# A change to a kernel

A Trainium2 kernel in raw Bass. Each change is traced through the code before it is run; then its result is given, and at the end why.

## The inputs

From the reference program:

~~~python
kernel_name = 'mk_prb_d2_jaxref_r8_2739e7'
~~~

The reference program's inputs, by name, type and shape:

~~~text
L0_attn_hidden_states: float32 [4, 512, 256]
L0_attn_w_qkv: float32 [768, 256]
L0_attn_b_qkv: float32 [768]
L0_attn_w_out: float32 [256, 256]
L0_attn_b_out: float32 [256]
L0_ffn_gate_weight: float32 [16, 256]
L0_ffn_w_gate: float32 [16, 256, 176]
L0_ffn_w_up: float32 [16, 256, 176]
L0_ffn_w_down: float32 [16, 176, 256]
L0_ffn_ws_gate: float32 [256, 352]
L0_ffn_ws_up: float32 [256, 352]
L0_ffn_ws_down: float32 [352, 256]
L1_attn_w_qkv: float32 [384, 256]
L1_attn_b_qkv: float32 [384]
L1_attn_w_out: float32 [256, 256]
L1_attn_b_out: float32 [256]
L1_ffn_W1: float32 [7, 256, 256]
L1_ffn_Wg: float32 [7, 256, 256]
L1_ffn_W2: float32 [7, 256, 256]
L1_ffn_Ws1: float32 [256, 256]
L1_ffn_Wsg: float32 [256, 256]
L1_ffn_Ws2: float32 [256, 256]
L1_ffn_gate_w: float32 [256, 7]
L1_ffn_gate_b: float32 [7]
L1_ffn_biases: float32 [7]
~~~

## The kernel

This version passes the check below. Parts that the changes do not touch are left out, as marked.

~~~python
import concourse.bass as bass
from concourse import mybir
from contextlib import ExitStack
P = 128
B, S, H = 4, 512, 256
T = B * S
TT = T // P
KH = H // P
QT = S // P
E0, TOP0, F0, FS0 = 16, 4, 176, 352
E1, TOP1, F1 = 7, 3, 256
NE, TOP, F = (E0, E1), (TOP0, TOP1), (F0, F1)
NPAIR = tuple(-(-(T * k // P + e - 1) // 2) for e, k in zip(NE, TOP))
PAD = 4 * P
ROWS = tuple(-(-2 * n * P // PAD) * PAD for n in NPAIR)
# ... lines 16 to 21 left out
NCH1 = (E1 + 1) * KH
NFS0, NFS1 = 3, F1 // P
# ... lines 24 to 33 left out
def program(nc, x_in, aw0_in, aw1_in, ws0_in, moe0_in, moe1_in, pad_in, const_in, bias_in, out):
# ... lines 35 to 37 left out
    with ctx:
# ... lines 39 to 41 left out
        def sem(name):
            return ctx.enter_context(nc.semaphore(name))
# ... lines 44 to 63 left out
        xt_hi = [place(f"xt_hi{l}", c, [P, KH, T], f32r) for l, c in enumerate((xt0, xt1))]
        xt_lo = [place(f"xt_lo{l}", c + 4096, [P, KH, T], f32r) for l, c in enumerate((xt0, xt1))]
        xn = [place(f"xn{l}", c, [P, TT, HX]) for l, c in enumerate((xn0, xn1))]
# ... lines 67 to 70 left out
        def areas(l, cols):
            e, k = NE[l], TOP[l]
            shapes = {"r8": [TT, 8], "m8": [TT, 8], "i8": [TT, 8], "fi": [TT, k], "oh": [TT, k, e], "mask": [TT, e],
                      "tmp": [TT, k, e], "scan0": [25, e], "scan1": [25, e], "base": [TT, e], "cmpb": [2 * NPAIR[l] * e]}
# ... lines 75 to 83 left out
        w_shared = [[place(f"wsh0_{f}", work0 + 2 * WD * f, [P, 2, WD], f32r) for f in range(NFS0)],
                    [place(f"wsh1_{f}", c, [P, 2, WD], f32r) for f, c in enumerate((xt1 + 8192, on1 + 4104))]]
# ... lines 86 to 91 left out
        xb = [place(f"xb{l}", a, [P, 2, 2, HX]) for l, (a, c) in enumerate(two)]
        xbh = [place(f"xbh{l}", a + 1032, [P, 2, 2 * KH, P], f32r) for l, (a, c) in enumerate(two)]
        xbl = [place(f"xbl{l}", a + 2056, [P, 2, 2 * KH, P], f32r) for l, (a, c) in enumerate(two)]
        sgb = [place(f"sgb{l}", a, [P, 2, F1]) for l, a in enumerate(hidden)]
        hb = [place(f"hb{l}", a + 512, [P, 2, F1]) for l, a in enumerate(hidden)]
        hbh = [place(f"hbh{l}", c, [P, 2, 2 * KH, P], f32r) for l, (a, c) in enumerate(two)]
        hbl = [place(f"hbl{l}", c + 1024, [P, 2, 2 * KH, P], f32r) for l, (a, c) in enumerate(two)]
        yb = [place(f"yb{l}", c + 2048, [P, 2, 2, H]) for l, (a, c) in enumerate(two)]
        yg = [[place(f"yg{l}_{b}", c, [P, TOP[l], QT, H]) for b, c in enumerate(at)] for l, at in
              enumerate(((xt1, xt1 + 8192, on1, M + 15872), [M + TOP[1] * QT * H * b for b in range(B)]))]
        shared = (work0 + 4608, M + 12288)
        hs_hi = [place(f"hs_hi{l}", c, [P, 4, S], f32r) for l, c in enumerate(shared)]
        hs_lo = [place(f"hs_lo{l}", c + 2048, [P, 4, S], f32r) for l, c in enumerate(shared)]
        sgs = [place(f"sgs{l}", c + 4096, [P, 2, S]) for l, c in enumerate(shared)]
        hhs = [place(f"hhs{l}", c + 5120, [P, 2, S]) for l, c in enumerate(shared)]
        psum = ctx.enter_context(nc.psum_tensor("psum", [P, 8, 512], f32))
# ... lines 108 to 110 left out
        before, ones = const[:, CF0:CF0 + P], const[:, CF0 + P:CF0 + 2 * P]
# ... lines 112 to 145 left out
        qk_hi, qk_lo = tr(4, S), tr(4, S)
        v_hi, v_lo = tr(QT, H), tr(QT, H)
        p_hi, p_lo = tr(QT, S), tr(QT, S)
        c_hi, c_lo = tr(KH, S), tr(KH, S)
        vt = tf(KH, S)
        prob = tf(QT, S)
# ... lines 152 to 154 left out
        qc, kc = tr(KH, 3, S), tr(3, S)
        qs = [tr(S) for _ in range(2)]
        km = [tr(R, S) for _ in range(4)]
        mz = tr(QT, P)
        qm_both = place("qm", on1 + 4104, [P, 2, S], f32r)
        qm = [qm_both[:, n, :] for n in range(2)]
        kv = tf(S)
        va = tf(QT, NG * 32)
        pt = [tf(R, S), tf(R, S), place("pt2", M + 32848, [P, R, S])]
        ot = tf(S)
        mx = tf(2, QT * R)
        rec = place("rec", SM + 2560, [P, QT * R, 2])
        lt = [place("lt0", rt0 + 5088, [P, B, S]), work_f1[:, 1536:1536 + T].rearrange("p (b t) -> p b t", b=B)]
        s_x, s_c = [sem(f"s_xin{b}") for b in range(B)], sem("s_c")
        s_lt, s_lx, s_zero, s_nm = (sem(n) for n in ("s_lt", "s_lx", "s_zero", "s_nm"))
        s_raw, s_split, s_wh = sem("s_raw"), sem("s_split"), sem("s_wh")
        s_dve, s_xb, s_ve, s_rt = sem("s_dve"), sem("s_xb"), sem("s_ve"), sem("s_rt")
        s_xn, s_xnT, s_xh, s_xl = sem("s_xn"), sem("s_xnT"), sem("s_xh"), sem("s_xl")
        s_lg, s_ex, s_exd, s_lc = sem("s_lg"), sem("s_ex"), sem("s_exd"), sem("s_lc")
        a_pj, a_hi, a_lo, a_vt, a_vx = sem("a_pj"), sem("a_hi"), sem("a_lo"), sem("a_vt"), sem("a_vx")
        a_vh, a_vl, a_sc, a_m, a_n = sem("a_vh"), sem("a_vl"), sem("a_sc"), sem("a_m"), sem("a_n")
# ... lines 176 to 182 stand in the diff
        w_raw, w_hi, w_pool, w_dve = [sem(f"w_raw{i}") for i in range(3)], sem("w_hi"), sem("w_pool"), sem("w_dve")
        m_raw, m_whi, m_wlo, m_ps = [sem(f"m_raw{i}") for i in range(4)], sem("m_whi"), sem("m_wlo"), sem("m_ps")
        m_xb, m_st = ([sem(f"{n}{i}") for i in range(2)] for n in ("m_xb", "m_st"))
        m_ix, m_tx, m_xh, m_xl = (sem(n) for n in ("m_ix", "m_tx", "m_xh", "m_xl"))
        m_u, m_sg, m_h, m_pad = sem("m_u"), sem("m_sg"), sem("m_h"), sem("m_pad")
        m_th, m_hh, m_hl, m_d, m_y = (sem(n) for n in ("m_th", "m_hh", "m_hl", "m_d", "m_y"))
        m_yg, m_fin = [sem(f"m_yg{b}") for b in range(B)], sem("m_fin")
        def pairs(l, n):
            return n + l * NPAIR[0]
        def pairs_by_two(l, step, n):
            return step * (n + l * (NPAIR[0] // 2))
        def blocks_of(l, j):
            return 1 if l == 0 and j == NPAIR[0] - 1 else 2
        def landed(l, i, n):
            before_it = NPAIR[0] // 2 if l else 0
            short = i == (NPAIR[0] - 1) % 2 and n + before_it >= NPAIR[0] // 2
            return 32 * (n + before_it) - (16 if short else 0)
        def tiles(l, n):
            return n + l * B * NFS0
        def batches(l, n):
            return n + l * B
        def layers(l, n):
            return n + l
        def scattered(l, n):
            return n + l * 16 * TT * TOP0
        def choices(l, n):
            return 2 * (n + l * TOP0)
        def sums(l, b):
            return b if l == 0 else B - 1 + b
        b_pj, b_kv, b_hi, b_lo, b_vt, b_va = (sem(n) for n in ("b_pj", "b_kv", "b_hi", "b_lo", "b_vt", "b_va"))
        b_qd, b_kd, b_sn, b_mx = (sem(n) for n in ("b_qd", "b_kd", "b_sn", "b_mx"))
        b_m1, b_m2, b_mt, b_qm, b_st, b_ex = (sem(n) for n in ("b_m1", "b_m2", "b_mt", "b_qm", "b_st", "b_ex"))
        b_km = sem("b_km")
        b_pv, b_ot, b_ox, b_rc, b_on, b_nt = (sem(n) for n in ("b_pv", "b_ot", "b_ox", "b_rc", "b_on", "b_nt"))
        b_nh, b_nl, b_o, b_y = (sem(n) for n in ("b_nh", "b_nl", "b_o", "b_y"))
# ... lines 218 to 230 left out
                return w[:, 0:WD], w[:, WD:2 * WD]
            return w_shared[1][n - E1 * KH][:, 0, :], w_shared[1][n - E1 * KH][:, 1, :]
        def expert0(e):
            return wexp[0][:, e * WE0:(e + 1) * WE0]
        def xt_bank(layer, b, k):
            return ((0, 2), (3, 0), (6, 7), (4, 5))[b][k] if layer == 1 else 2 * b + k
        def routes(b, s):
            return isinstance(b, int) and b == 0 and s == NG
        def turns(s, following):
            never = QT * R
            return {"maxima": 2, "outputs": 11, "values": 12 if s == NG + 1 else never,
                    "project": 13 if following and NG - 3 <= s < NG else never}
        ring, read = {}, []
        def next_bank(engine, use, reader, value):
            if len(read) >= 3:
                engine.wait_ge(*read[-3])
            ring[use] = psum[:, (len(read) + 1) % 3, :]
            read.append((reader, value))
# ... lines 249 to 254 stand in the diff
                sp.dma_start(x[:, b * QT:(b + 1) * QT, :],
                             x_in[b * S:(b + 1) * S, :].rearrange("(p t) h -> p t h", t=QT)).then_inc(s_x[b], 16)
            sp.dma_start(const[:], const_in).then_inc(s_c, 16)
            sp.dma_start(bias[:], bias_in).then_inc(s_c, 16)
            sp.dma_start(raw0[:], aw0_in).then_inc(s_raw, 16)
            sp.dma_start(ws_raw[:], ws0_in.rearrange("(f p) c -> p f c", p=P)).then_inc(m_ws, 16)
            sp.wait_ge(s_split, SPLIT_A0)
            for l in range(2):
                n = ROWS[l] // PAD
                sp.dma_start(xg[l].rearrange("(n p) h -> n p h", p=PAD),
                             pad_in[l * PAD:(l + 1) * PAD, :].unsqueeze(0).broadcast_to([n, PAD, HX])).then_inc(m_init, 16)
            def load_expert(e):
                if e >= 3:
                    low_ready(sp, e - 3)
                sp.dma_start(stage0[:, e % 3, :], moe0_in[e * P:(e + 1) * P, :]).then_inc(w_raw[e % 3], 16)
            def load_first_pairs(l):
                for j in range(2):
                    sp.dma_start(xb[l][:, j], pair_rows(l, j)).then_inc(m_xb[j], 16)
            def load_results(l, b, k):
                r = k * T + b * S
                sp.dma_start(yg[l][b][:, k], yk[l][r:r + S, :].rearrange("(p t) h -> p t h", t=QT)).then_inc(m_yg[b], 16)
            for e in range(9):
                load_expert(e)
            sp.wait_ge(m_scat, scattered(0, 16 * TT * TOP0))
# ... lines 279 to 281 left out
            low_ready(sp, 13)
            low_ready(sp, E0 - 1)
            sp.wait_ge(m_tx, 11)
            sp.dma_start(raw1[0][:], aw1_in[:, 0:AWA]).then_inc(s_raw, 16)
            sp.dma_start(raw1[1][:], aw1_in[:, AWA:AW1]).then_inc(s_raw, 16)
            sp.wait_ge(s_split, SPLIT_A1)
            for i in range(2):
                sp.wait_ge(m_st[i], landed(0, i, NPAIR[0] // 2))
# ... lines 290 to 292 left out
            def stack_keys(u):
                b, g = u // NG, u % NG
                if g == 0:
                    sp.wait_ge(b_lo, 3 * b + (2 if b else 1))
                if u:
                    sp.wait_ge(b_kd, u * R * 16)
                if u < 4:
                    sp.wait_ge(b_km, u + 3)
                else:
                    sp.wait_ge(b_st, 2 * QT * (u - 3))
                for r in range(R):
                    sp.dma_start(km[u % 4][24 * r:24 * r + 24, r, :].bitcast(f32),
                                 kc[g * HD:(g + 1) * HD].bitcast(f32)).then_inc(b_kd, 16)
            def stack_queries(u):
                b, g = u // NG, u % NG
                if g % 4 == 0:
                    sp.wait_ge(b_lo, 3 * b + (3 if g else 1 if b else 2))
                if u:
                    sp.wait_ge(b_qd, u * 16)
                if u >= 2:
                    sp.wait_ge(b_qm, u - 1)
                else:
                    sp.wait_ge(b_km, u + 1)
                sp.dma_start(qs[u % 2][0:24 * R, :].bitcast(f32),
                             qc[g % 4 * 32:g % 4 * 32 + 32, g // 4].bitcast(f32)).then_inc(b_qd, 16)
            for u in range(B * NG):
                stack_keys(u)
                stack_queries(u)
            def load_weights(n):
                if n >= 4:
                    sp.wait_ge(m_wlo, n - 3)
                sp.dma_start(stage1[:, n % 4, :], moe1_in[n * P:(n + 1) * P, :]).then_inc(m_raw[n % 4], 16)
            for n in range(4):
                load_weights(n)
            sp.wait_ge(m_scat, scattered(1, 16 * TT * TOP1))
            sp.wait_ge(b_nt, 2 * B)
            load_first_pairs(1)
            for n in range(4, NCH1):
                load_weights(n)
            for i in range(2):
                sp.wait_ge(m_st[i], landed(1, i, len(range(i, NPAIR[1], 2))))
# ... lines 334 to 345 stand in the diff
            nc.gpsimd.memset(zero[:, 1:2], -0.5).then_inc(s_zero, 1)
            pool.wait_ge(s_zero, 2)
            def high(o, i):
                return nc.gpsimd.tensor_tensor(o, i, zero[:, 0:1].broadcast_to([P, i.shape[1]]), ALU.add)
            def root(layer, b):
                pool.wait_ge(s_ve, layer * B + b + 1)
                nc.gpsimd.tensor_tensor(rs[:, 2, b * QT:(b + 1) * QT], rs[:, 0, b * QT:(b + 1) * QT],
                                        zero[:, 1:2].broadcast_to([P, QT]), ALU.pow).then_inc(s_rt, 1)
            for b in range(B):
                root(0, b)
            def add_bias(layer, t):
                nc.gpsimd.tensor_tensor(x[:, t, :], x[:, t, :], bo[layer], ALU.add).then_inc(s_xb, 1)
            def dispatch(l, n):
                k, t = n // TT, n % TT
                if n == 0:
                    pool.wait_ge(m_slot, layers(l, 1))
                    pool.wait_ge(m_init, 2 * 16)
                    pool.wait_ge(s_xn, (l + 1) * TT)
                if t == 0:
# ... lines 365 to 368 left out
                    nc.gpsimd.tensor_tensor(column(0), token, choice[:, k:k + 1].broadcast_to([P, TT]), ALU.add).then_inc(m_dc, 1)
# ... lines 370 to 374 left out
            def results(l, j):
                pool.wait_ge(m_ix, pairs(l, j + 1))
                pool.wait_ge(m_y, pairs(l, j + 1))
# ... lines 378 to 380 left out
            def low_down(e):
                w, r = expert0(e), stage0[:, e % 3, :]
                pool.wait_ge(w_hi, e + 1)
                down = slice(WR0 - H, WR0)
# ... lines 385 to 392 left out
            def add_results(b):
                pool.wait_ge(m_yg[b], 16 * (TOP0 + TOP1))
                nc.gpsimd.tensor_tensor(yg[1][b][:, 1], yg[1][b][:, 1], yg[1][b][:, 2], ALU.add).then_inc(m_ps, 1)
# ... lines 396 to 402 left out
            for n in range(TT * TOP0):
# ... lines 404 to 411 left out
            for j in range(NPAIR[0]):
# ... lines 413 to 419 left out
                if j == 18:
                    for i, c in enumerate((slice(0, AWA), slice(AWA, AW1))):
# ... lines 422 to 426 left out
            for b in range(B):
                for g in range(NG):
                    pool.wait_ge(b_mt, b * NG + g + 1)
                    u = b * NG + g - 12
                    if 0 <= u < TT:
                        for i in range(TOP1):
                            dispatch(1, u * TOP1 + i)
            for j in range(NPAIR[1]):
# ... lines 435 to 442 left out
        def _(pe):
# ... lines 444 to 454 left out
            def logits(layer, b, o):
                gate_hi, gate_lo = (w0_hi[2], w0_lo[2]) if layer == 0 else (w1_hi[2], w1_lo[2])
                tok = slice(b * S, (b + 1) * S)
# ... lines 458 to 467 left out
            def to_tokens(bank, y_hi, y_lo, w_hi, w_lo, first, last):
                for t in range(QT):
                    tok = slice(t * P, (t + 1) * P)
# ... lines 471 to 478 left out
            def shared_up(l, j, nf):
                k, f = j // nf, j % nf
                if j >= 2:
                    pe.wait_ge(f_h, tiles(l, j - 1))
                tok = slice(k * S, (k + 1) * S)
                for c in range(2):
                    for i in range(KH):
                        col = slice((c * KH + i) * P, (c * KH + i + 1) * P)
                        ins = mm3(psum[:, 2 * c + j % 2, :], w_shared[l][f][:, 0, col], w_shared[l][f][:, 1, col],
                                  xt_hi[l][:, i, tok], xt_lo[l][:, i, tok], i == 0, i == KH - 1)
                ins.then_inc(f_gu, 1)
            def shared_down(l, j, nf):
                k, f = j // nf, j % nf
                pe.wait_ge(f_lo, tiles(l, j + 1))
                if k >= 1 and f == 0:
                    pe.wait_ge(f_y, batches(l, k))
                to_tokens(6, hs_hi[l][:, j % 4, :], hs_lo[l][:, j % 4, :], w_shared[l][f][:, 0, WC:WD], w_shared[l][f][:, 1, WC:WD],
                          f == 0, f == nf - 1).then_inc(f_dn, 1)
            def pair_t(l, j):
                pe.wait_ge(m_xb[j % 2], pairs_by_two(l, 16, j // 2 + 1))
                if j >= 1:
                    pe.wait_ge(m_xl, pairs(l, j))
# ... lines 501 to 505 left out
            def pair_up(l, j, off):
                width = 2 * F[l]
                pe.wait_ge(m_xl, pairs(l, j + 1))
                if j >= 2:
                    pe.wait_ge(m_h, pairs(l, j - 1))
# ... lines 511 to 519 left out
            def hidden_t(l, j):
                pe.wait_ge(m_h, pairs(l, j + 1))
                if j >= 1:
                    pe.wait_ge(m_hl, pairs(l, j))
# ... lines 524 to 528 left out
            def pair_down(l, j, off):
                pe.wait_ge(m_hl, pairs(l, j + 1))
                if j >= 2:
                    pe.wait_ge(m_y, pairs(l, j - 1))
# ... lines 533 to 535 left out
                    hi, lo = ([q[l][:, j % 2, i * KH + c, :] for c in range(KH)] for q in (hbh, hbl))
                    if l == 0:
                        w = [wexp[0][:, bass.ds(off[i] + a, H)] for a in (WR0 - 2 * H, WE0 - H, WR0 - H)]
                        nc.tensor.matmul(o, hi[0], w[0], start=i == 0, stop=False)
                        nc.tensor.matmul(o, hi[0], w[1], start=False, stop=False)
                        nc.tensor.matmul(o, lo[0], w[0], start=False, stop=False)
                        nc.tensor.matmul(o, hi[1], w[2], start=False, stop=False)
                        ins = nc.tensor.matmul(o, lo[1], w[2], start=False, stop=i == last)
                    else:
                        for c in range(KH):
                            w = [wexp[1][:, bass.ds(off[i] + ((2 * c + q) * WD + 2 * F1), H)] for q in range(2)]
                            nc.tensor.matmul(o, hi[c], w[0], start=i == 0 and c == 0, stop=False)
                            nc.tensor.matmul(o, hi[c], w[1], start=False, stop=False)
                            ins = nc.tensor.matmul(o, lo[c], w[0], start=False, stop=i == last and c == KH - 1)
                ins.then_inc(m_d, 1)
            def experts_ready(l, j):
                for e in (2 * j, 2 * j + 1):
                    if e < NE[l]:
                        if l == 0:
# ... lines 555 to 561 stand in the diff
                        banks_free(4)
                        pair_t(l, 0)
                    if j + 1 < NPAIR[l]:
                        pair_t(l, j + 1)
                    if j < NPAIR[l]:
                        offs[j] = [pe.value_load(eid[0:1, 2 * j + i:2 * j + i + 1], min_val=0,
                                                 max_val=(NE[l] - 1) * (WE0, WE1)[l]) for i in range(blocks_of(l, j))]
                        experts_ready(l, j)
                        if j < 2:
                            banks_free(2 * j)
                        pair_up(l, j, offs[j])
                    if 0 <= j - 1 < NPAIR[l]:
                        hidden_t(l, j - 1)
# ... lines 575 to 580 stand in the diff
                tokens_t(0, b)
            def project0(n0, n1, b1, o0):
                for n in range(n0, n1):
                    for i in range(KH):
                        ins = mm3(psum[:, o0 + n - n0, :], w0_hi[0][:, i, n * P:(n + 1) * P], w0_lo[0][:, i, n * P:(n + 1) * P],
                                  xt_hi[0][:, i, bass.ts(b1, S)], xt_lo[0][:, i, bass.ts(b1, S)], i == 0, i == KH - 1)
                    ins.then_inc(a_pj, 1)
            def values_by_key0(b1):
                for t in range(QT):
                    for c in range(KH):
                        ins = nc.tensor.transpose(psum[:, 6 + t // 2, (t % 2) * H + c * P:(t % 2) * H + (c + 1) * P],
                                                  vt[:, c, t * P:(t + 1) * P], ident)
                    if t % 2:
                        ins.then_inc(a_vx, 1)
            def attention0(b, last):
                pe.wait_ge(a_lo, b * 4 + 4)
                for t in range(QT):
                    if t == 2:
                        pe.wait_ge(a_y, b + 1)
                    for i in range(KH):
                        q = slice(t * P, (t + 1) * P)
# ... lines 602 to 636 left out
            shared_up(0, 0, NFS0)
            shared_up(0, 1, NFS0)
            pe.wait_ge(s_lc, 1)
            for j in range(B * NFS0):
                if j + 2 < B * NFS0:
                    shared_up(0, j + 2, NFS0)
# ... lines 643 to 649 left out
            pe.wait_ge(f_y, batches(0, B))
# ... lines 651 to 659 left out
            routed(0, after_attention0)
            pe.wait_ge(m_y, pairs(0, NPAIR[0]))
            NP, NQ = NG * QT * R, NG * QT
            def project(n, b1, o):
                for i in range(KH):
                    ins = mm3(o, w1_hi[0][:, i, n * P:(n + 1) * P], w1_lo[0][:, i, n * P:(n + 1) * P],
                              xt_hi[1][:, i, bass.ts(b1, S)], xt_lo[1][:, i, bass.ts(b1, S)], i == 0, i == KH - 1)
# ... lines 667 to 753 left out
            def sum_results(b, bank):
                pe.wait_ge(m_yg[b], 16 * TOP0)
                for c in range(2):
                    for k in range(1, TOP0):
                        ins = nc.tensor.matmul(psum[:, bank + c, :], ident, yg[0][b][:, k, 2 * c:2 * c + 2, :],
                                               start=(k == 1), stop=(k == TOP0 - 1))
                ins.then_inc(m_ps, 1)
# ... lines 761 to 793 left out
                    ins.then_inc(b_nt, 1)
            pe.wait_ge(b_on, B * NG // 2)
            attention_t(0)
            attention_t(1)
            pe.wait_ge(b_ot, B * NG // 2)
            for t in range(QT):
                ins = nc.tensor.transpose(psum[:, 7, t * P:(t + 1) * P], ot[:, t * P:(t + 1) * P], ident)
            ins.then_inc(b_ox, 1)
            attention_t(2)
            for b in range(B):
                if b == 1:
                    pe.wait_ge(b_on, B * NG // 2 + 1)
                    attention_t(B - 1)
                tok = slice(b * S, (b + 1) * S)
                pe.wait_ge(b_nl, 2 * b + 2)
                for i in range(KH):
                    ins = to_tokens(2 * b, on_hi[:, i, tok], on_lo[:, i, tok], w1_hi[1][:, i, :], w1_lo[1][:, i, :],
                                    i == 0, i == KH - 1)
# ... lines 812 to 821 stand in the diff
                if j + 2 < B * NFS1:
                    shared_up(1, j + 2, NFS1)
                shared_down(1, j, NFS1)
        @block.scalar
        def _(act):
            def copy(o, i):
                return nc.scalar.copy(o, i)
            def high_parts(layer, b):
                for k in range(KH):
                    act.wait_ge(s_xnT, layer * 2 * B + b * KH + k + 1)
                    copy(xt_hi[layer][:, k, b * S:(b + 1) * S], psum[:, xt_bank(layer, b, k), :]).then_inc(s_xh, 1)
            def normalised(layer, b):
                act.wait_ge(s_nm, layer * B + b + 1)
                for t in range(b * QT, (b + 1) * QT):
                    nc.scalar.activation(xn[layer][:, t, 0:H], x[:, t, :], ACT.Identity, scale=rs[:, 4, t:t + 1],
                                         bias=rs[:, 7, t:t + 1]).then_inc(s_xn, 1)
            def logits(layer, b, o):
                act.wait_ge(s_lg, layer * B + b + 1)
                copy(lt[layer][:, b, :], o).then_inc(s_lt, 1)
# ... lines 841 to 854 left out
            def pair_high(l, j):
                act.wait_ge(m_tx, pairs(l, j + 1))
                if j >= 2:
                    act.wait_ge(m_u, pairs(l, j - 1))
                n = blocks_of(l, j) * H
                copy(xbh[l][:, j % 2].rearrange("p c t -> p (c t)")[:, 0:n], psum[:, 4, 0:n]).then_inc(m_xh, 1)
            def pair_silu(l, j):
                act.wait_ge(m_u, pairs(l, j + 1))
                if j >= 1:
                    act.wait_ge(m_h, pairs(l, j))
# ... lines 865 to 867 left out
            def hidden_high(l, j):
                act.wait_ge(m_th, pairs(l, j + 1))
                if j >= 2:
                    act.wait_ge(m_d, pairs(l, j - 1))
                n = blocks_of(l, j) * H
                copy(hbh[l][:, j % 2].rearrange("p c t -> p (c t)")[:, 0:n], psum[:, 5, 0:n]).then_inc(m_hh, 1)
            def pair_out(l, j):
                act.wait_ge(m_d, pairs(l, j + 1))
                if j >= 2:
                    act.wait_ge(m_st[j % 2], landed(l, j % 2, j // 2))
                act.wait_ge(m_ix, pairs(l, j + 1))
# ... lines 879 to 882 left out
            def load_pair(l, j):
                act.wait_ge(m_ix, pairs(l, j - 1))
                act.dma_start(xb[l][:, j % 2, 0:blocks_of(l, j)], pair_rows(l, j)).then_inc(m_xb[j % 2], 16)
            def routed(l, weights):
                pair_high(l, 0)
                load_pair(l, 2)
                for j in range(NPAIR[l] + 2):
                    if j + 1 < NPAIR[l]:
                        pair_high(l, j + 1)
                        if j + 3 < NPAIR[l]:
                            load_pair(l, j + 3)
                    if j < NPAIR[l]:
                        pair_silu(l, j)
                    if 0 <= j - 1 < NPAIR[l]:
                        hidden_high(l, j - 1)
                    if j >= 2:
                        pair_out(l, j - 2)
                    weights(j)
# ... lines 901 to 962 left out
            act.wait_ge(m_scat, scattered(0, 16 * TT * TOP0))
            def more_experts(j):
                for e in {0: (9, 10), 1: (11,), 2: (12,), 3: (13,), 4: (14,), 5: (15,)}.get(j, ()):
                    high_expert(e)
                if j == 20:
                    act.wait_ge(s_raw, 3 * 16)
                    for i, c in enumerate((slice(0, AWA), slice(AWA, AW1))):
                        copy(awr[1][:, c], raw1[i][:]).then_inc(s_wh, 1)
            routed(0, more_experts)
            act.wait_ge(s_split, SPLIT_A1)
            for i in range(2):
                act.wait_ge(m_st[i], landed(0, i, NPAIR[0] // 2))
            for b in range(B):
                for k in (2, 3):
                    r = k * T + b * S
                    act.dma_start(yg[0][b][:, k], yk[0][r:r + S, :].rearrange("(p t) h -> p t h", t=QT)).then_inc(m_yg[b], 16)
            for n in range(2):
                copy(qs[n], zero[:, 0:1].broadcast_to([P, S])).then_inc(b_km, 1)
            for n in range(4):
                copy(km[n], max_rows.unsqueeze(2).broadcast_to([P, R, S])).then_inc(b_km, 1)
# ... lines 983 to 1044 left out
            def weights_high(n):
                act.wait_ge(m_raw[n % 4], 16 * (n // 4 + 1))
                if n >= 10:
                    act.wait_ge(b_o, B)
                if n < E1 * KH:
                    o = wexp[1][:, n * 2 * WD:n * 2 * WD + WD]
                else:
                    o = w_shared[1][n - E1 * KH][:, 0, :]
                copy(o, stage1[:, n % 4, :]).then_inc(m_whi, 1)
            act.wait_ge(m_scat, scattered(1, 16 * TT * TOP1))
            for n in range(2 * B):
                act.wait_ge(b_nt, n + 1)
                b, k = n // KH, n % KH
                copy(on_hi[:, k, b * S:(b + 1) * S], psum[:, n, :]).then_inc(b_nh, 1)
            for n in range(10):
                weights_high(n)
            def more_weights(j):
                for n in (2 * j + 10, 2 * j + 11):
                    if n < NCH1:
# ... lines 1064 to 1069 stand in the diff
            done = [0]
            def then(ins):
                done[0] += 1
                ins.then_inc(s_dve, 1)
                dve.wait_ge(s_dve, done[0])
            def moments(layer, b):
                for t in range(b * QT, (b + 1) * QT):
                    ins = v.bn_stats(st[:, t, :], x[:, t, :])
                then(ins)
                for t in range(b * QT, (b + 1) * QT):
                    ins = v.bn_aggr(mv[:, t, :], st[:, t, :])
                then(ins)
                tiles = slice(b * QT, (b + 1) * QT)
                v.tensor_scalar(rs[:, 0, tiles], mv[:, tiles, 1], EPS, None, ALU.add).then_inc(s_ve, 1)
            def root(layer, b):
                tiles = slice(b * QT, (b + 1) * QT)
                ve, r0, t1, rstd = (rs[:, i, tiles] for i in (0, 2, 3, 4))
                dve.wait_ge(s_rt, layer * B + b + 1)
                then(v.tensor_tensor(t1, r0, r0, ALU.mult))
                then(v.tensor_tensor(t1, t1, ve, ALU.mult))
                then(v.tensor_scalar(t1, t1, -0.5, 1.5, ALU.mult, ALU.add))
# ... lines 1091 to 1093 left out
            def low_parts(layer, b):
                for k in range(KH):
                    dve.wait_ge(s_xh, layer * 2 * B + b * KH + k + 1)
                    tok = slice(b * S, (b + 1) * S)
                    v.tensor_tensor(xt_lo[layer][:, k, tok], psum[:, xt_bank(layer, b, k), :], xt_hi[layer][:, k, tok].bitcast(f32),
                                    ALU.subtract).then_inc(s_xl, 1)
            def take_logits(layer, ne):
# ... lines 1101 to 1104 left out
                else:
                    v.tensor_tensor(lg[:, :, 0:ne], logits, gate_b.unsqueeze(1).broadcast_to([P, TT, ne]),
                                    ALU.add).then_inc(s_lc, 1)
                dve.wait_ge(s_lc, layer + 1)
            def add_to_tokens(tiles, bank):
                return v.tensor_tensor(x[:, tiles, :], x[:, tiles, :],
                                       psum[:, bank:bank + 2, :].rearrange("p c (t h) -> p (c t) h", h=H), ALU.add)
# ... lines 1112 to 1122 left out
            def mask_steps(l):
                e, k, q = NE[l], TOP[l], rt[l]
                p, r8, m8, i8, fi, oh, mask = pr[:, :, 0:e], q["r8"], q["m8"], q["i8"], q["fi"], q["oh"], q["mask"]
                if l == 1:
                    note(v.memset(r8[:], -3.0e38))
                    yield
                dve.wait_ge(s_exd, l + 1)
                note(v.reduce_sum(sm1, p, AX.X))
                yield
                noted()
                note(v.reciprocal(mx1, sm1))
                yield
                noted()
                note(v.tensor_tensor(p, p, mx1.unsqueeze(2).broadcast_to([P, TT, e]), ALU.mult))
                yield
                noted()
                if l == 1:
                    note(v.tensor_tensor(r8[:, :, 0:e], p, route_b.unsqueeze(1).broadcast_to([P, TT, e]), ALU.add))
                    yield
                    noted()
                ranked = lg if l == 0 else r8
                for t in range(TT):
                    note(v.max(m8[:, t, :], ranked[:, t, :]))
                    yield
                    noted()
                    note(v.max_index(i8[:, t, :], m8[:, t, :], ranked[:, t, :]))
                    yield
                noted()
                note(v.tensor_copy(fi[:], i8[:, :, 0:k]))
                yield
# ... lines 1153 to 1156 left out
                yield
                noted()
                v.reduce_sum(mask[:], oh[:].rearrange("p t k e -> p t e k"), AX.X).then_inc(m_mask, 1)
                yield
# ... lines 1161 to 1169 left out
            def slot_steps(l):
                e, k, q, nb = NE[l], TOP[l], rt[l], 2 * NPAIR[l]
# ... lines 1172 to 1174 left out
                yield
                noted()
                for n, d in enumerate((1, 2, 4, 8)):
                    a, c = scan[n % 2], scan[(n + 1) % 2]
                    note(v.tensor_tensor(c[:, 8:25, :], a[:, 8:25, :], a[:, 8 - d:25 - d, :], ALU.add))
                    yield
# ... lines 1181 to 1184 left out
                yield
                noted()
                note(v.reduce_sum(nblk, cb, AX.X))
                yield
# ... lines 1189 to 1192 left out
                yield
                noted()
                note(v.reduce_sum(first_block, ce, AX.X))
                yield
                noted()
                note(v.tensor_tensor(base[:], base[:], scan[0][:, 8:24, :], ALU.add))
                yield
                noted()
                note(v.scalar_tensor_tensor(out=base[:], in0=first_block.unsqueeze(1).broadcast_to([P, TT, e]),
                                            scalar=float(P), in1=base[:], op0=ALU.mult, op1=ALU.add))
                yield
                noted()
                note(v.tensor_tensor(tmp[:], oh[:], base[:].unsqueeze(2).broadcast_to([P, TT, k, e]), ALU.mult))
                yield
                noted()
                note(v.reduce_sum(fi[:], tmp[:], AX.X))
                yield
                noted()
                note(v.tensor_copy(slot[l][:], fi[:].rearrange("p t k -> p (t k)")))
                yield
                note(v.tensor_tensor(tmp[:], oh[:], p.unsqueeze(2).broadcast_to([P, TT, k, e]), ALU.mult))
                yield
# ... lines 1215 to 1217 left out
                yield
                noted()
                if l == 1:
                    note(v.reduce_sum(mx1, weight, AX.X))
                    yield
                    noted()
                    note(v.reciprocal(sm1, mx1))
                    yield
                    noted()
                    note(v.tensor_tensor(weight, weight, sm1.unsqueeze(2).broadcast_to([P, TT, k]), ALU.mult))
                    yield
                    noted()
                at = q["cmpb"][0:1, :].rearrange("p (b e) -> p b e", e=e)
                note(v.tensor_tensor(at, blocks[0:1, 0:nb].unsqueeze(2).broadcast_to([1, nb, e]),
                                     first_block[0:1].unsqueeze(1).broadcast_to([1, nb, e]), ALU.is_ge))
                yield
                noted()
                note(v.reduce_sum(small[0:1, 0:nb], at, AX.X))
                yield
                noted()
                v.tensor_scalar(eid[0:1, 0:nb], small[0:1, 0:nb], -1.0, float((WE0, WE1)[l]),
                                ALU.add, ALU.mult).then_inc(m_slot, 1)
                dve.wait_ge(m_slot, layers(l, 1))
                yield
            def shared(l, nf, between):
# ... lines 1243 to 1249 stand in the diff
                    if j % nf == 0 and j:
                        add_shared(j // nf - 1)
                    between(j, 0)
                    dve.wait_ge(f_hi, tiles(l, j + 1))
                    v.tensor_tensor(hs_lo[l][:, j % 4, :], hhs[l][:, j % 2, :], hs_hi[l][:, j % 4, :].bitcast(f32),
                                    ALU.subtract).then_inc(f_lo, 1)
                    between(j, 1)
                add_shared(B - 1)
            def pair_index(l, j):
                dve.wait_ge(m_xb[j % 2], pairs_by_two(l, 16, j // 2 + 1))
                if j >= 8:
                    dve.wait_ge(m_st[j % 2], landed(l, j % 2, j // 2 - 3))
                nb = blocks_of(l, j)
                v.tensor_copy(dest[:, j % 8, 0:nb], xb[l][:, j % 2, 0:nb, H:H + 1].rearrange("p n o -> p (n o)"))
                v.tensor_copy(share[:, j % 8, 0:nb], xb[l][:, j % 2, 0:nb, H + 1:HX].rearrange("p n o -> p (n o)")).then_inc(m_ix, 1)
            def pair_low(l, j):
                dve.wait_ge(m_xh, pairs(l, j + 1))
                n = blocks_of(l, j) * H
                v.tensor_tensor(xbl[l][:, j % 2].rearrange("p c t -> p (c t)")[:, 0:n], psum[:, 4, 0:n],
                                xbh[l][:, j % 2].rearrange("p c t -> p (c t)")[:, 0:n].bitcast(f32), ALU.subtract).then_inc(m_xl, 1)
            def pair_hidden(l, j):
                dve.wait_ge(m_sg, pairs(l, j + 1))
                if j >= 1:
                    dve.wait_ge(m_th, pairs(l, j))
# ... lines 1274 to 1277 left out
                v.tensor_tensor(hb[l][:, 0:nb, 0:F[l]], sgb[l][:, 0:nb, 0:F[l]], g[:, :, F[l]:2 * F[l]], ALU.mult).then_inc(m_h, 1)
            def hidden_low(l, j):
                dve.wait_ge(m_hh, pairs(l, j + 1))
# ... lines 1281 to 1283 left out
            def routed(l, weights):
                pair_index(l, 0)
                pair_low(l, 0)
                for j in range(NPAIR[l] + 1):
                    if j + 1 < NPAIR[l]:
                        pair_index(l, j + 1)
                        pair_low(l, j + 1)
                    if j < NPAIR[l]:
                        pair_hidden(l, j)
                    if j >= 1:
                        hidden_low(l, j - 1)
                    weights(j)
            def combine0(b, bank):
                dve.wait_ge(f_y, batches(0, b + 1))
                dve.wait_ge(s_xb, TT)
                dve.wait_ge(m_yg[b], 16 * TOP0)
                tiles = slice(b * QT, (b + 1) * QT)
                for k in range(1 if b else TOP0):
                    noted()
                    note(v.tensor_tensor(x[:, tiles, :], x[:, tiles, :], yg[0][b][:, k], ALU.add))
                if b:
                    dve.wait_ge(m_ps, sums(0, b))
                    noted()
# ... lines 1307 to 1314 stand in the diff
                    if k == 0:
                        yield
                noted()
            def projections(b1, o0, between=lambda n: None):
                for n in range(4):
                    dve.wait_ge(a_hi, b1 * 4 + (n + 1))
                    v.scalar_tensor_tensor(out=qk_lo[:, n, :], in0=psum[:, o0 + n, :], scalar=bq0[:, n:n + 1],
                                           in1=qk_hi[:, n, :].bitcast(f32), op0=ALU.add, op1=ALU.subtract).then_inc(a_lo, 1)
                    between(n)
            for b in range(B):
                dve.wait_ge(s_x[b], 16)
                moments(0, b)
                if b >= 1:
                    root(0, b - 1)
            low_parts(0, 0)
            root(0, B - 1)
            low_parts(0, 1)
            dve.wait_ge(s_wh, 1)
            v.tensor_tensor(awr[0][:, AW0:2 * AW0], raw0[:], awr[0][:, 0:AW0].bitcast(f32),
                            ALU.subtract).then_inc(s_split, 1)
# ... lines 1335 to 1339 left out
            def routing0(j, half):
# ... lines 1341 to 1343 left out
                if j == 7 and half == 0:
                    place_totals(0, psum[:, 4, :])
                if (7, 0) <= (j, half) <= (9, 0):
                    for _ in range(3):
                        next(to_slots, None)
                if (j, half) == (B * NFS0 - 1, 1):
# ... lines 1350 to 1352 left out
            dve.wait_ge(f_y, batches(0, B))
# ... lines 1354 to 1362 left out
            def attention0(b, last):
# ... lines 1364 to 1375 left out
                for t in range(QT):
                    dve.wait_ge(a_ph, b * QT + (t + 1))
                    q = slice(t * P, (t + 1) * P)
# ... lines 1379 to 1389 left out
                add_to_tokens(bass.ts(b, QT), 2).then_inc(a_y, 1)
            v.memset(sm[:, 3, 0:1], 0.0).then_inc(a_y, 1)
            values_by_key0(0)
            def low_expert(e):
                w, r = expert0(e), stage0[:, e % 3, :]
                dve.wait_ge(w_hi, e + 1)
                down = slice(WR0 - H, WR0)
# ... lines 1397 to 1403 left out
            dve.wait_ge(m_scat, scattered(0, 16 * TT * TOP0))
# ... lines 1405 to 1409 left out
            routed(0, more_experts)
# ... lines 1411 to 1425 left out
            def compact(n, b1, o, at):
                dve.wait_ge(b_hi, b1 * 3 + (at + 1))
                if n < 2:
                    v.scalar_tensor_tensor(out=qc[:, n, 2, :], in0=o, scalar=bq1[:, n:n + 1],
                                           in1=qc[:, n, 0, :].bitcast(f32), op0=ALU.add, op1=ALU.subtract).then_inc(b_lo, 1)
# ... lines 1431 to 1449 left out
            def stage(b, s, last, early={}):
# ... lines 1451 to 1453 left out
                for i in range(QT * R):
# ... lines 1455 to 1462 left out
                    if i == turn["maxima"] + 1 and s >= 1:
                        dve.wait_ge(b_mt, b * NG + s)
                        v.tensor_tensor(qm[(s - 1) % 2], ring["maxima", b * NG + s - 1], qs[(s - 1) % 2].bitcast(f32),
                                        ALU.add).then_inc(b_qm, 1)
# ... lines 1467 to 1509 left out
            dve.wait_ge(m_scat, scattered(1, 16 * TT * TOP1))
            for n in range(2 * B):
                dve.wait_ge(b_nh, n + 1)
                b, k = n // KH, n % KH
                v.tensor_tensor(on_lo[:, k, b * S:(b + 1) * S], psum[:, n, :], on_hi[:, k, b * S:(b + 1) * S].bitcast(f32),
                                ALU.subtract).then_inc(b_nl, 1)
            def low_chunk(n):
                w_high, w_low = chunk(n)
                dve.wait_ge(m_whi, n + 1)
                v.tensor_tensor(w_low, stage1[:, n % 4, :], w_high.bitcast(f32), ALU.subtract).then_inc(m_wlo, 1)
            for b in range(B):
                low_chunk(2 * b)
                low_chunk(2 * b + 1)
                dve.wait_ge(b_o, b + 1)
                add_to_tokens(slice(b * QT, (b + 1) * QT), 2 * b).then_inc(b_y, 1)
            dve.wait_ge(b_y, B)
            low_chunk(8)
            low_chunk(9)
            def more_weights(j):
                for n in (2 * j + 10, 2 * j + 11):
                    if n < NCH1:
                        low_chunk(n)
            routed(1, more_weights)
            dve.wait_ge(s_xb, 2 * TT)
            def all_results():
                for b in range(B):
                    for _ in combine1(b):
# ... lines 1537 to 1545 stand in the diff
                pass
def kernel(**inputs):
    import numpy as np
    import concourse.bacc as bacc
    from concourse.bass_utils import run_bass_kernel_spmd
    a = {k: np.ascontiguousarray(v) for k, v in inputs.items()}
    zeros = lambda *s: np.zeros(s, np.float32)
    def halves(w):
        return w.reshape(KH, P, -1).transpose(1, 0, 2).reshape(P, -1)
    def columns(vec):
        return vec.reshape(-1, P).T
    aw0 = np.concatenate([halves(a["L0_ffn_gate_weight"].T), halves(a["L0_attn_w_qkv"].T),
                          halves(a["L0_attn_w_out"].T)], 1)
    gate1 = np.concatenate([a["L1_ffn_gate_w"], zeros(H, 1)], 1)
    aw1 = np.concatenate([halves(gate1), halves(a["L1_attn_w_qkv"].T), halves(a["L1_attn_w_out"].T)], 1)
    def shared(gate, up, down):
        n = gate.shape[1]
        pad = -n % P
        gate, up = (np.concatenate([w, zeros(H, pad)], 1) for w in (gate, up))
# ... lines 1565 to 1592 left out
    const[:, CF - 5 - TT:CF - 5] = np.arange(TT) // QT * S + np.arange(P)[:, None] * QT + np.arange(TT) % QT
# ... lines 1594 to 1614 left out
    return r.results[0]["out_0"].reshape(B, S, H)
~~~

## The check

Each version is built for the chip and then run in the instruction-level simulator with its race detector on. The run must end, and the outputs must be finite and agree with the reference within bounds. A version can fail by a data race, a semaphore race, a deadlock, NaN or inf, wrong values, a read of memory that it has not written, or a refusal by the build. The simulator fills memory that was never written with NaN and refuses most reads of bytes that still belong to an earlier tile. The race detector takes semaphore waits and drains, with what follows from them, as order. Queue order serves between TensorE's matmuls and transposes, except in the row-tile case below; on another engine it does not order a compute instruction's write after an earlier compute instruction's read, whatever the distance. It also counts as data races, when nothing orders them, two engines on one PSUM bank and 32-partition quadrant, reads included; two matmuls from different row tiles of one tiling mode into one bank and quadrant; and two Pool instructions in which different Q7 cores both read or both write the same 16 partitions, the cores being counted from each operand's start partition. A wait on an engine's compute instruction covers its earlier compute instructions. Most reads of SBUF or PSUM bytes last written under another tensor's name are refused, padding included.

## Change 1, to the kernel above

~~~diff
--- before.py
+++ after.py
@@ -176,7 +176,7 @@
         a_e, a_r, a_p, a_pt, a_ph, a_pl = (sem(n) for n in ("a_e", "a_r", "a_p", "a_pt", "a_ph", "a_pl"))
         a_cx, a_ch, a_cl, a_o, a_y = (sem(n) for n in ("a_cx", "a_ch", "a_cl", "a_o", "a_y"))
         f_gu, f_s, f_h, f_hi, f_lo, f_dn, f_y = (sem(n) for n in ("f_gu", "f_s", "f_h", "f_hi", "f_lo", "f_dn", "f_y"))
-        s_out = sem("s_out")
+        s_out, f_half = sem("s_out"), sem("f_half")
         m_mask, m_pre, m_tot, m_slot = (sem(n) for n in ("m_mask", "m_pre", "m_tot", "m_slot"))
         m_init, m_dc, m_scat = sem("m_init"), sem("m_dc"), sem("m_scat")
         m_ws, m_wsh, m_wsl = sem("m_ws"), sem("m_wsh"), sem("m_wsl")
@@ -249,6 +249,8 @@
             return ring[use]
         def pair_rows(l, j):
             return xg[l][j * 2 * P:(j * 2 + blocks_of(l, j)) * P, :].rearrange("(n p) h -> p n h", p=P)
+        def out_rows(b):
+            return out[b * S:(b + 1) * S, :].rearrange("(p t) h -> p t h", t=QT)
         @block.sync
         def _(sp):
             for b in range(B):
@@ -334,12 +336,14 @@
             for b in range(B):
                 for k in range(TOP1):
                     load_results(1, b, k)
-            for b in range(B):
+            for b in range(B - 1):
                 sp.wait_ge(f_y, batches(1, b + 1))
                 sp.wait_ge(m_fin, b + 1)
-                sp.dma_start(out[b * S:(b + 1) * S, :].rearrange("(p t) h -> p t h", t=QT),
-                             x[:, b * QT:(b + 1) * QT, :]).then_inc(s_out, 16)
-            sp.wait_ge(s_out, 16 * B)
+                sp.dma_start(out_rows(b), x[:, b * QT:(b + 1) * QT, :]).then_inc(s_out, 16)
+            sp.wait_ge(f_half, 1)
+            sp.wait_ge(m_fin, B)
+            sp.dma_start(out_rows(B - 1)[:, 0:2], x[:, TT - QT:TT - 2, :]).then_inc(s_out, 16)
+            sp.wait_ge(s_out, 16 * (B + 1))
         @block.gpsimd
         def _(pool):
             nc.gpsimd.memset(zero[:, 0:1], 0.0).then_inc(s_zero, 1)
@@ -555,7 +559,7 @@
                             low_ready(pe, e)
                         else:
                             pe.wait_ge(m_wlo, KH * (e + 1))
-            def routed(l, banks_free):
+            def routed(l, banks_free, before_last=lambda: None):
                 offs = {}
                 for j in range(NPAIR[l] + 2):
                     if j == 0:
@@ -575,6 +579,8 @@
                     if j >= 2:
                         if j == 2:
                             banks_free(6)
+                        if j == NPAIR[l] + 1:
+                            before_last()
                         pair_down(l, j - 2, offs[j - 2])
             pe.wait_ge(s_c, 32)
             for b in range(B):
@@ -812,10 +818,11 @@
                 ins.then_inc(b_o, 1)
             def after_outputs(bank):
                 pe.wait_ge(b_y, bank // 2 + 1)
-            routed(1, after_outputs)
-            pe.wait_ge(m_wlo, NCH1)
-            pe.wait_ge(m_h, pairs(1, NPAIR[1]))
-            shared_up(1, 0, NFS1)
+            def first_shared():
+                pe.wait_ge(m_wlo, NCH1)
+                pe.wait_ge(m_h, pairs(1, NPAIR[1]))
+                shared_up(1, 0, NFS1)
+            routed(1, after_outputs, first_shared)
             shared_up(1, 1, NFS1)
             pe.wait_ge(m_y, pairs(1, NPAIR[1]))
             for j in range(B * NFS1):
@@ -1064,6 +1071,9 @@
                         weights_high(n)
             routed(1, more_weights)
             shared(1, NFS1)
+            act.wait_ge(m_fin, B)
+            act.wait_ge(f_y, batches(1, B))
+            act.dma_start(out_rows(B - 1)[:, 2:4], x[:, TT - 2:TT, :]).then_inc(s_out, 16)
         @block.vector
         def _(dve):
             v = nc.vector
@@ -1243,7 +1253,13 @@
                 def add_shared(k):
                     noted()
                     dve.wait_ge(f_dn, tiles(l, (k + 1) * nf))
-                    add_to_tokens(slice(k * QT, (k + 1) * QT), 6).then_inc(f_y, 1)
+                    if l == 0 or k < B - 1:
+                        add_to_tokens(slice(k * QT, (k + 1) * QT), 6).then_inc(f_y, 1)
+                        return
+                    for c, done_half in enumerate((f_half, f_y)):
+                        half = x[:, k * QT + 2 * c:k * QT + 2 * c + 2, :]
+                        v.tensor_tensor(half, half, psum[:, 6 + c, :].rearrange("p (t h) -> p t h", h=H),
+                                        ALU.add).then_inc(done_half, 1)
                 for j in range(B * nf):
                     dve.wait_ge(f_s, tiles(l, j + 1))
                     v.tensor_tensor(hhs[l][:, j % 2, :], sgs[l][:, j % 2, :], psum[:, 2 + j % 2, :], ALU.mult).then_inc(f_h, 1)
@@ -1307,8 +1323,9 @@
                     note(add_to_tokens(tiles, bank))
                 noted()
             def combine1(b):
-                dve.wait_ge(f_y, batches(1, b + 1))
                 dve.wait_ge(m_ps, sums(1, b + 1))
+                if b:
+                    dve.wait_ge(f_y, batches(1, b))
                 for k in range(2):
                     noted()
                     note(v.tensor_tensor(x[:, b * QT:(b + 1) * QT, :], x[:, b * QT:(b + 1) * QT, :], yg[1][b][:, k], ALU.add))
@@ -1537,9 +1554,10 @@
                         yield
                     v.memset(rs[:, 7, b:b + 1], 0.0).then_inc(m_fin, 1)
                     yield
+                    yield
             to_tokens = all_results()
             def add_results(j, half):
-                if j >= 3 and j % 2:
+                if j >= 2:
                     next(to_tokens, None)
             shared(1, NFS1, add_results)
             for _ in to_tokens:
~~~

### Trace

1. The diff, hunk by hunk.
- A new semaphore `f_half` and a helper `out_rows(b)`.
- SP: batches 0 to 2 are stored as before. For batch 3, SP waits on `f_half` and `m_fin` and stores tile columns 0:2. The `s_out` target becomes 16·5 = 80.
- PE: `routed` gains `before_last`, called at j == NPAIR+1 before the last `pair_down`. `first_shared` runs `shared_up(1, 0)` there (PSUM banks 0 and 2).
- ACT: the last half of batch 3 is stored after `m_fin` ≥ 4 and `f_y` ≥ 8.
- DVE `add_shared`: for layer 1, k = 3, two half adds from banks 6 and 7 increment `f_half` and `f_y`.
- DVE `combine1`: the wait `f_y, batches(1, b + 1)` is replaced by `f_y, batches(1, b)`, and only for b > 0.
- DVE `all_results` gets an extra yield per batch, and `add_results` steps it on both halves of every j ≥ 2.

2. Are the stores sound? There are three whole stores, one half on SP and one half on ACT, which makes 5·16 = 80, matching `16 * (B + 1)`. `QT` = 4 and `TT` = 16, so SP reads tiles 12:14 and ACT reads 14:16, paired with `[:, 0:2]` and `[:, 2:4]` of the rows. The two halves are disjoint. `f_half` has one increment and one waiter value. `f_y` reaches 4 (layer 0) + 3 + 1 = 8 = `batches(1, B)`, after the second half add. Both halves also wait for `m_fin` ≥ 4. The stores are covered.

3. Does `shared_up(1, 0)` inside `routed` collide in PSUM? It writes `psum[:, 2 * c + j % 2]`, that is banks 0 and 2. The moved waits `m_wlo, NCH1` and `m_h, pairs(1, NPAIR[1])` come with it. The last `m_h` comes from DVE's multiply over the last pair, after ACT's `m_sg`, so the readers of the pair-up results are finished. `pair_up`'s bank lines are left out, but the old position had the same two waits in front of this call. The last `pair_down` waits on `m_hl`, which does not depend on this call. `m_wlo` = 16 comes from `low_chunk` for n up to 15, in `more_weights(0)` to `more_weights(2)`, long before the end. No cycle arises there.

4. The half adds: `psum[:, 6 + c, :]` viewed as [P, 2, 256] against x tiles 12+2c to 13+2c. The shapes agree with the former two-bank view, and there is one PSUM input. `noted()` and `f_dn` precede them. Legal.

5. The new stepping of `to_tokens`. For each batch, the first `next` runs the k = 0 add and stops at `if k == 0: yield`. The second runs the k = 1 add, the trailing `noted()` and the memset on `m_fin`, then yields. The third only reaches the extra yield. Numbering the calls: j=2 gives 1, 2; j=3 gives 3, 4; j=4 gives 5, 6; j=5 gives 7, 8; j=6 gives 9, 10; j=7 gives 11, 12. So batch 0 adds are calls 1 and 2, batch 1 adds are 4 and 5, batch 2 adds are 7 and 8, and batch 3 adds are 10 and 11.

6. `add_shared(j // nf - 1)` is issued at j = 2, 4, 6 for k = 0, 1, 2, directly before `between(j, 0)`, and for k = 3 after the loop. Question: what orders it against the combine adds, which read and write the same `x` tiles on DVE?
- Batch 2: calls 7 and 8 at j=5 precede `add_shared(2)` at j=6, and `noted()` in `add_shared` waits for them.
- Batch 3: calls 10 and 11 precede `add_shared(3)`, again behind `noted()`.
These two are ordered.

7. Batch 0 at j=2. DVE issues `add_shared(0)`: x[:, 0:4, :] += banks 6 and 7, `.then_inc(f_y, 1)`. Next is `between(2, 0)`, call 1: `dve.wait_ge(m_ps, sums(1, 1))`, no `f_y` wait because b = 0, then `noted()`, then x[:, 0:4, :] += yg[1][0][:, 0]. Does anything wait for `add_shared(0)`?
- `m_ps` ≥ 4 is met by Pool's `add_results(0)`, whose printed wait is `m_yg[0]`, for loads that SP issued without any layer-1 `f_y`.
- The body of `noted()` is left out. Its use around `note` and the printed `then` point to a wait on the `s_dve` count, and `add_shared(0)` increments only `f_y`. The passing `combine0` and `combine1` both spelled out an `f_y` wait beside `noted()`, in keeping with that.
- The other DVE waits here (`f_s` before the add, `f_hi` after the call) do not lie between the two adds.
So the second add reads and writes bytes that the first one reads and writes, with no wait between. The Trainium skill's Vector page warns that the pipeline flush does not make a same-engine read-after-write safe. The check likewise does not let DVE queue order place a write after an earlier read.

8. Batch 1 shows the same gap. Call 4 (j=3) does k = 0 after `f_y` ≥ 5, which covers only `add_shared(0)`. At j=4 `add_shared(1)` adds into x[:, 4:8, :], and call 5 follows at once with `noted()` and the k = 1 add into those tiles. The last noted instruction is the k = 0 add, older than `add_shared(1)`, and nothing waits for `f_y` ≥ 6. This does not rest on `m_ps` at all, since that wait was passed in call 4.

9. Remaining places: deadlock. DVE at j=6 waits for `m_ps` ≥ 7, from Pool after SP's loads, which sit before SP's stores. ACT's `m_fin` wait comes after its `shared(1, NFS1)`, so DVE is not held by it. `f_y, batches(1, b)` in call 10 asks for 7, reached at j=6 by `add_shared(2)`. No hang is found.

10. Weighing. Stores, halves and PE reordering hold. The weakened `f_y` wait leaves `add_shared(0)` then combine 0 unordered on DVE, and `add_shared(1)` then the second add of combine 1. Both follow from fixed program order, so the detector should meet the first on every schedule. The forecast is a data race on `x`; the remaining doubt is the unseen body of `noted()`.

Verdict before the run: it fails with a data race (chance of passing: 6 in 100).

### Result

The version failed with a data race.

~~~text
RaceCondition: Single-core race (core 0)
READ(x_49) without proper synchronization with prior op WRITE(x_49) which is DVE instruction #1517, but this READ is only synchronized with DVE instructions through #1515.
Prior Instruction I-20773 : DVE TensorTensor wait:S[f_dn]>=14 out=[dt.float32@x_49_set:[[4096, 128], [1, 1024]]] in=[dt.float32@x_49_set:[[4096, 128], [1, 1024]], dt.float32@psum_set+3072:[[4096, 128], [1, 1024]]] op=AluOpType.add  update:S[f_y]++1
Current Instruction I-20776 : DVE TensorTensor wait:S[s_dve]>=181 out=[dt.float32@x_49_set:[[4096, 128], [1, 1024]]] in=[dt.float32@x_49_set:[[4096, 128], [1, 1024]], dt.float32@yg1_0_132_set:[[3072, 128], [1, 1024]]] op=AluOpType.add  update:S[s_dve]++1
~~~

## Trying a fix

Steps 7 and 8 name this fault. Prior I-20773 is `add_shared(0)` (`f_dn` 14, `f_y`); current I-20776 is call 1's add of `yg[1][0][:, 0]`, synchronised through DVE #1515, short of #1517. A wait inside `add_shared` closes both gaps; `combine1` would need a different count per call.

~~~diff
--- before.py
+++ after.py
@@ -1256,4 +1256,6 @@
                     if l == 0 or k < B - 1:
                         add_to_tokens(slice(k * QT, (k + 1) * QT), 6).then_inc(f_y, 1)
+                        if l == 1:
+                            dve.wait_ge(f_y, batches(l, k + 1))
                         return
                     for c, done_half in enumerate((f_half, f_y)):
~~~

DVE now waits for `f_y` 5, 6 and 7 right after the add that supplies each count, so calls 1 and 5 start behind it. The awaited add is already issued, so no deadlock arises, and later `f_y` increments follow the wait. Layer 0 keeps its wait in `combine0`; the last halves are not combined again. What remains is a fault hidden until now, perhaps around the earlier `shared_up(1, 0)`, whose neighbouring bank and placement lines are left out. Chance of passing: 86 in 100.

The patched version passed the check.

The pass confirms that a wait on `f_y` behind each layer-1 whole add cures the fault; the patched version was not run on a chip. "A different count per call" is too strong: one wait for 5 before call 1 serves both calls of batch 0, and beyond it only call 5 needs a count, 6; call 4 needs none, because `add_shared(0)` touches other tiles. After `add_shared(2)` the wait is not needed against the race, since no later add touches those tiles. The `if b:` wait in `combine1` is now redundant and could go.

## Why change 1 failed

The rule, as the check applies it, is that a Vector instruction that reads bytes written by an earlier Vector instruction needs a semaphore wait or a drain between the two; the Vector page likewise does not count the pipeline flush as such an order. In the passing kernel `dve.wait_ge(f_y, batches(1, b + 1))`, at the head of `combine1`, protected these adds.

The chip is unclear: the page measured stale tails read by the next op, whereas this read starts at the head of an equal-length tile (not run).

The trace in hindsight. The forecast was right, by the right cause; step 7 decided it. Recounted: `sums(1, 1)` = 4, `batches(1, B)` = 8, `NCH1` = 16, calls 10 and 11 for batch 3.
The doubt about the left-out `noted()` is settled as far as the race goes: the printed `S[s_dve]>=181` does not cover the add. Steps 6 and 8 also leaned on that body, and step 3 on the left-out bank lines of `pair_up`. No message reported step 8's second gap (batch 1 after `add_shared(1)`), because the failing run stopped at the first; the patched version closes it, since the wait for `f_y` ≥ 6 now stands before call 5.

To carry over. When a semaphore wait between two in-place instructions on one engine is weakened or moved, follow the program order (here by numbering the generator's calls against the loop) and check, for every batch, which one comes second and whether there stands before it a wait that counts, itself or through another engine's wait, the increment of the first one or of a later compute instruction of the same engine, or a drain between the two.
